# A change to a kernel

A Trainium2 kernel in raw Bass. Each change is traced through the code before it is run; then its result is given, and at the end why.

## The inputs

The reference program's inputs, by name, type and shape:

~~~text
x: float32 [32, 56, 256]
ctx_512: float32 [32, 1500, 64]
L0_xattn_Wq: float32 [2048, 256]
L0_xattn_w_kc_q: float32 [16, 128, 192]
L0_xattn_w_kc_kv: float32 [16, 128, 64]
L0_xattn_W_qr: float32 [16, 192, 64]
L0_xattn_W_kr: float32 [16, 64, 64]
L0_xattn_Wo: float32 [256, 2048]
L0_ffn_gate_weight: float32 [16, 256]
L0_ffn_expert_bias: float32 [16]
L0_ffn_gate_proj: float32 [16, 128, 256]
L0_ffn_up_proj: float32 [16, 128, 256]
L0_ffn_down_proj: float32 [16, 256, 128]
L0_ffn_shared_gate: float32 [128, 256]
L0_ffn_shared_up: float32 [128, 256]
L0_ffn_shared_down: float32 [256, 128]
L1_xattn_Wq: float32 [2048, 256]
L1_xattn_w_kc_q: float32 [16, 128, 192]
L1_xattn_w_kc_kv: float32 [16, 128, 64]
L1_xattn_W_qr: float32 [16, 192, 64]
L1_xattn_W_kr: float32 [16, 64, 64]
L1_xattn_Wo: float32 [256, 2048]
L1_ffn_gate_w: float32 [8, 256]
L1_ffn_w_up: float32 [704, 256]
L1_ffn_w_gate: float32 [704, 256]
L1_ffn_w_down: float32 [256, 704]
L1_ffn_up_A: float32 [8, 16, 256]
L1_ffn_up_B: float32 [8, 704, 16]
L1_ffn_gate_A: float32 [8, 16, 256]
L1_ffn_gate_B: float32 [8, 704, 16]
L1_ffn_down_A: float32 [8, 16, 704]
L1_ffn_down_B: float32 [8, 256, 16]
~~~

## The kernel

This version passes the check below. Parts that the changes do not touch are left out, as marked.

~~~python
from contextlib import ExitStack
import concourse.bass as bass
import numpy as np
from concourse import mybir
ALU = mybir.AluOpType
ACT = mybir.ActivationFunctionType
AX = mybir.AxisListType
F32 = mybir.dt.float32
F32R = mybir.dt.float32r
B, S, L, D = 32, 56, 1500, 256
H, HK, DC, DCQ, DR = 16, 128, 64, 192, 64
BG = 8
G = B // BG
NT = BG * S
NQ = H * S
HQ = NQ // 2
LT, LP = 12, 125
LB = L // 3
KT = D // 128
HALF = DCQ // 2
NMAX = NQ // 128
NPROB = 4
POOL_TILES = 10
E0, TOP0, GRP0 = 16, 4, 4
E1, RANK = 8, 16
I0 = 128
HID = 704
MT = -(-HID // 128)
RT = NT // 112
TR = NT // RT
NEG = -3.0e38
EPS = 1e-5
WSLOT = 4
HSLOT = 3
def head_rows(t):
    return (128 * t + 127) // S
def schedule(layer):
    steps = []
    spin = [0]
    def add(kind, *key, region=None):
        steps.append((kind, key, region))
    def turn():
        spin[0] += 1
        return 3 + (spin[0] - 1) % 3
    def keys(j):
        for c in range(3):
            add("keyT", j, c, region=turn())
    def maxima(j, tiles):
        for t in tiles:
            for c in range(3):
                add("smax", j, t, c, region=turn())
    for h in range(HSLOT - 1):
        add("wsplit", h)
    add("rotate", 0)
    add("mean", 0, region=2)
    add("rope", 0)
    add("var", 0, region=5)
    add("xsplit", 0)
    add("rotate", 1)
    add("rope", 1)
    spin[0] = 0
    keys(0)
    done = 0
    ahead = 2
    for h in range(H + ahead):
        if h + HSLOT - 1 < H:
            add("wsplit", h + HSLOT - 1)
        if layer == 0:
            if h < H:
                add("qwide", h, region=h % 2)
            if 1 <= h <= H:
                add("query", h - 1, region=2)
        elif h < H:
            add("query", h, region=h % 3)
        while done < NMAX and head_rows(done) <= h - ahead:
            maxima(0, [done])
            done += 1
    maxima(0, range(done, NMAX))
    add("maxneg", 0)
    add("maxT", 0, region=turn())
    last = None
    for c in range(3):
        add("kone", 0, c)
    for j in range(BG):
        for t in range(LT):
# ... lines 86 to 95 left out
            if j + 1 < BG:
                if t == 0:
                    keys(j + 1)
                if 2 <= t < NMAX + 2:
                    maxima(j + 1, [t - 2])
                if t == NMAX + 2:
                    add("maxneg", j + 1)
                if t == NMAX + 3:
                    add("maxT", j + 1, region=turn())
            if t == NMAX + 2 and j:
                add("norm", j - 1, region=turn())
            if t == 3 and j + 2 < BG:
                add("rotate", j + 2)
            if t == NMAX + 3 and j + 2 < BG:
                add("rope", j + 2)
    add("mix", *last)
    add("context", BG - 1)
    add("norm", BG - 1, region=turn())
    add("attn", region=0)
    add("mean", 1, region=2)
    add("var", 1, region=5)
    add("route", region=1)
    add("xsplit", 1)
    if layer == 0:
        for i in range(2):
            add("esplit", i)
        add("gateup", 0, region=0)
        add("cwT", region=3)
        for i in range(E0 + 1):
            if i:
                add("gateup", i, region=i % 2)
                add("down", i - 1)
                add("weight", i, region=3 + i % 2)
            if i + 2 <= E0:
                add("esplit", i + 2)
            add("hidden", i)
        add("down", E0)
    else:
        add("lora", region=0)
        add("mask", region=1)
        add("tokw", region=1)
        for m in range(MT):
# ... lines 138 to 146 left out
    def __init__(self, steps, filled, drained):
        self.full, self.empty, self.at, self.before = filled, drained, {}, {}
        used = [0] * len(filled)
        for kind, key, region in steps:
            if region is not None:
                self.before[kind, key] = (region, used[region])
                used[region] += 1
                self.at[kind, key] = (region, used[region])
        self.used = used
    def room(self, eng, kind, *key):
        r, n = self.before[kind, key]
        if n:
            eng.wait_ge(self.empty[r], n)
    def filled(self, kind, *key):
        r, n = self.at[kind, key]
        return self.full[r], n
    def drained(self, kind, *key):
        r, n = self.at[kind, key]
        return self.empty[r], n
    def signal_filled(self, kind, *key):
        return self.full[self.at[kind, key][0]], 1
    def signal_drained(self, kind, *key):
        return self.empty[self.at[kind, key][0]], 1
def rope_tables():
    def table(n, dim):
        inv = (1.0 / 10000.0 ** (np.arange(0, dim, 2, dtype=np.float32) / np.float32(dim))).astype(np.float32)
        f = np.arange(n, dtype=np.float32)[:, None] * inv[None, :]
        return np.repeat(np.sin(f), 2, axis=-1), np.repeat(np.cos(f), 2, axis=-1)
# ... lines 175 to 177 left out
    lay = lambda a: np.tile(a.T, (1, BG))
# ... lines 179 to 182 left out
def before_masks(n):
    return np.tril(np.ones((n, n), np.float32), -1).reshape(1, n * n)
def build_program(nc, a, scratch, out, x_mid):
    top = ExitStack()
    with top:
        def sb(name, shape, dt=F32, stack=top):
            return stack.enter_context(nc.sbuf_tensor(name, shape, dt))
        wide = [top.enter_context(nc.psum_tensor(f"wide{i}", [128, 2, 512], F32)) for i in range(2)]
        single = [top.enter_context(nc.psum_tensor(f"single{i}", [128, 512], F32)) for i in range(4)]
        region = wide + single
# ... lines 193 to 199 left out
        tie4 = sb("tie4", [TR, 16])
        tie8 = sb("tie8", [TR, 64])
        tie16 = sb("tie16", [TR, 256])
        bias0 = sb("bias0", [TR, E0])
        pick = sb("pick", [32 + E0, E0], F32R)
        s_names = ["load", "setup_full", "setup_const"] + [f"setup_copied_{i}" for i in range(2)]
        setup_sems = {n: top.enter_context(nc.semaphore(n)) for n in s_names}
        group_names = (
            [f"filled_{i}" for i in range(6)] + [f"drained_{i}" for i in range(6)]
            + [f"ctx_loaded_{j}" for j in range(1, BG)] + [f"weights_loaded_{i}" for i in range(WSLOT)] + [f"head_loaded_{i}" for i in range(HSLOT)] + ["ffn_loaded", "next_loaded", "stored", "rope_cos", "rope_sin", "rope_done", "keyh", "keyone",
               "centred", "squared", "std", "rstd", "normed", "qcos", "qrot", "qhigh", "mixed", "pool_sum", "dve_sum",
               "maxneg", "shift_loaded", "w_high", "w_low", "x_high", "x_low", "e_high", "e_low", "cw_high", "hid_high", "hid_low", "lora_high", "lora_low",
               "ffn_high", "ffn_low", "gate_up", "recip", "ctx_ready", "route_step", "routed", "gate_act",
               "hid_ready", "down_done", "acc_done", "lora_in", "tok_step",
               "tok_exp", "mask_ready", "lora_acc", "lora_z", "out_ready", "premix"])
        sems = {n: top.enter_context(nc.semaphore(n)) for n in group_names}
        nums = [s.num for s in sems.values()]
        group_range = range(min(nums), max(nums) + 1)
        setup_nums = [s.num for s in setup_sems.values()]
        setup_range = range(min(setup_nums), max(setup_nums) + 1)
        assert len(group_range) == len(nums) and len(setup_range) == len(setup_nums)
        with nc.Block() as block:
            load = setup_sems["load"]
            @block.sync
            def _(sp):
                for dst, name in ((cosk, "cosk"), (sink, "sink")):
                    sp.dma_start(dst[:].rearrange("p a b -> p (a b)"), a[name]).then_inc(load, 16)
                sp.dma_start(ident[:], a["ident"]).then_inc(load, 16)
                for dst, name in ((tie4, "tie4"), (tie8, "tie8"), (tie16, "tie16"), (bias0, "bias")):
                    src = a[name]
                    sp.dma_start(dst[:], src.broadcast_to([TR, src.shape[1]])).then_inc(load, 16)
                sp.wait_ge(load, 7 * 16)
            @block.vector
            def _(dve):
                nc.vector.memset(ones[:], 1.0)
                nc.vector.memset(mean_w[:], 1.0 / D)
                nc.vector.memset(eps[:], EPS)
                nc.vector.memset(pick[:].bitcast(F32), 0.0).then_inc(setup_sems["setup_const"], 1)
                dve.wait_ge(setup_sems["setup_const"], 1)
                dve.wait_ge(load, 7 * 16)
                for r in (0, 32):
                    nc.vector.tensor_copy(pick[r:r + E0, :], ident[r:r + E0, r:r + E0])
        nc.all_engine_barrier(sems_to_clear=setup_range)
        merge_weights(nc, a, scratch, region, setup_sems, setup_range, sb)
        for layer in range(2):
            with ExitStack() as work:
                run_layer(nc, layer, a, scratch, x_mid, out, sems, group_range, setup_sems, setup_range, sb, work,
                          region, mix_acc,
                          dict(ident=ident, ones=ones, mean_w=mean_w, eps=eps, cosk=cosk, sink=sink, tie4=tie4,
                               tie8=tie8, tie16=tie16, bias0=bias0, pick=pick))
def merge_weights(nc, a, scratch, region, sems, sems_range, sb):
    load, full, copied = sems["load"], sems["setup_full"], [sems["setup_copied_0"], sems["setup_copied_1"]]
    banks = [region[0][:, 0, :], region[0][:, 1, :], region[1][:, 0, :], region[1][:, 1, :]] + [region[i][:, :] for i in range(2, 6)]
    def raw_weights(n, stack):
        buf = lambda name, shape: sb(f"{name}_raw{n}", shape, stack=stack)
        r = dict(wq=buf("wq", [128, H, D]), kcq=buf("kcq", [128, H, DCQ]), kckv=buf("kckv", [128, H, DC]),
                 wo=buf("wo", [128, H, D]), wqr=buf("wqr", [DR, H, DCQ]), wkr=buf("wkr", [DR, H, DC]))
        loads = [(r["wqr"][:], a[f"wqr{n}"]), (r["wkr"][:], a[f"wkr{n}"]),
                 (r["wq"][:], a[f"wq{n}"].rearrange("(h k) f -> k h f", k=HK)),
                 (r["kcq"][:], a[f"kcq{n}"].rearrange("h k q -> k h q")),
                 (r["kckv"][:], a[f"kckv{n}"].rearrange("h k d -> k h d")),
                 (r["wo"][:], a[f"wo{n}"].rearrange("(h k) f -> k h f", k=HK))]
        return r, loads
# ... lines 263 to 270 left out
        def place(item):
            kind, h, c = item
            if kind == "wvo":
                p = 64 * (h // (H // 2))
                return m["wvo"][p:p + DC, h % (H // 2), :], (p, p + DC), D
            rows, width = {"w2": (HALF, 2 * DC), "w1": (128, DCQ), "w1t": (HALF, D), "wabs": (128, 2 * DC)}[kind]
            return m[kind][:, c, h, :], (0, rows), width
        with nc.Block() as block:
            @block.sync
            def _(sp):
                for dst, src in loads + later:
                    sp.dma_start(dst, src).then_inc(load, 16)
                for k in range(2):
                    sp.wait_ge(copied[k], (len(items) + 1 - k) // 2)
                for dst, src in stores:
                    sp.dma_start(dst, src).then_inc(load, 16)
                sp.wait_ge(load, 16 * (len(loads) + len(later) + len(stores)))
# ... lines 288 to 312 left out
            def copies(eng, k, copy):
                for i, item in enumerate(items):
                    if i % 2 == k:
                        dst, (p, q), width = place(item)
                        eng.wait_ge(full, i + 1)
                        copy(dst, banks[i % 8][p:q, 0:width]).then_inc(copied[k], 1)
            @block.scalar
            def _(act):
                copies(act, 0, lambda dst, src: nc.scalar.activation(dst, src, ACT.Copy))
            @block.vector
            def _(dve):
                copies(dve, 1, nc.vector.tensor_copy)
# ... lines 325 to 329 left out
            m = {"w1": sb("w1", [128, KT, H, DCQ], stack=stack0), "w2": sb("w2_0", [HALF, 2, H, 2 * DC], stack=stack0),
                 "wvo": sb("wvo_0", [128, H // 2, D], stack=stack0)}
# ... lines 332 to 336 left out
            m = {"w1t": sb("w1t", [HALF, 2, H, D], stack=stack0), "w2": sb("w2_1", [HALF, 2, H, 2 * DC], stack=stack0),
                 "wabs": sb("wabs", [128, KT, H, 2 * DC], stack=stack0), "wvo": sb("wvo_1", [128, H // 2, D], stack=stack0)}
            multiply(1, raw1, m, [], [],
                     [(scratch["wabs"].rearrange("h p (k q) -> p k h q", k=KT), m["wabs"][:]),
                      (scratch["wvo"][1], m["wvo"][:].rearrange("p h f -> p (h f)"))])
def run_layer(nc, layer, a, scratch, x_mid, out, sems, group_range, setup_sems, setup_range, sb, stack, region, mix_acc, c):
    n = str(layer)
    def buf(name, shape, dt=F32):
        return sb(name + n, shape, dt, stack=stack)
    def split_in_place(name, shape):
        with ExitStack() as first_use:
            values = sb(name + "_values" + n, shape, stack=first_use)
        return values, buf(name, shape, F32R)
    NE = E0 if layer == 0 else E1
    w = {"wvo": buf("wvo", [128, H // 2, D]), "router": buf("router", [128, KT, NE])}
    raw = buf("raw", [LP, 2, LT, DC])
    rope_c = buf("rope_c", [LP, LT, DC])
    rope_s = buf("rope_s", [LP, LT, DC])
    kv = buf("kv", [LP, 3, LT, DC])
    kparts = buf("kparts", [128, 2, L], F32R)
    kones = buf("kones", [DC + 1, L], F32R)
    ctx_raw = buf("ctx_raw", [128, 2, HQ])
    recip = buf("recip", [128, HQ])
    ctx_n = buf("ctx_n", [128, BG, HQ])
    maxpart = buf("maxpart", [128, 2, NMAX, 3])
    maxneg = buf("maxneg", [128, 2, NMAX])
    maxrow = buf("maxrow", [NMAX, 2, 128], F32R)
    x_in = buf("x_in", [128, KT, NT])
    x_cen = buf("x_cen", [128, KT, NT])
    x_std = buf("x_std", [128, NT])
    x_rstd = buf("x_rstd", [128, NT])
    x_n = buf("x_n", [128, KT, NT])
    x_res = buf("x_res", [128, KT, NT])
    x_high = buf("x_high", [128, KT, NT], F32R)
    x_low = buf("x_low", [128, KT, NT], F32R)
    if layer == 0:
        cosq = buf("cosq", [HALF, 2, NT])
        sinq = buf("sinq", [HALF, 2, NT])
        w_in, w_low = split_in_place("w_low", [128, HSLOT, KT, DCQ])
        w_high = buf("w_high", [128, HSLOT, KT, DCQ], F32R)
        w2 = buf("w2", [HALF, HSLOT, 2, 2 * DC])
    else:
        w_in, w_low = split_in_place("w_low", [128, HSLOT, KT, 2 * DC])
        w_high = buf("w_high", [128, HSLOT, KT, 2 * DC], F32R)
    with ExitStack() as attention:
        prob = sb("prob" + n, [LP, NPROB, NQ], stack=attention)
        sum_pool = sb("sum_pool" + n, [LP, 2, NQ], stack=attention)
        sum_dve = sb("sum_dve" + n, [LP, NQ], stack=attention)
        qhigh = sb("qhigh" + n, [128, BG, NQ], F32R, stack=attention)
        qlow = sb("qlow" + n, [DC + 1, BG, NQ], F32R, stack=attention)
    if layer == 0:
        qa = prob[0:HALF, 0:2, :].rearrange("p h (a b) -> p h a b", a=2)
        qb = prob[0:HALF, 2:4, :].rearrange("p h (a b) -> p h a b", a=2)
        qr = sum_pool[0:HALF, :, :].rearrange("p h (a b) -> p h a b", a=2)
        gact = buf("gact", [128, 2, NT])
        hid = buf("hid", [128, 2, NT])
        hid_high = buf("hid_high", [128, 2, NT], F32R)
        hid_low = buf("hid_low", [128, 2, NT], F32R)
        cwT = buf("cwT", [32 + E0, NT], F32R)
        x_sq = gact
    else:
        sact = buf("sact", [128, 2, NT])
        hid = buf("hid", [128, 2, 2, NT])
        gate_up = buf("gate_up", [128, 2, NT])
        hsum = buf("hsum", [128, 2, NT])
        x_sq = hid[:, 0, :, :]
        mask_rows = buf("mask_rows", [TR, 2, RT, 128])
        tokmax = buf("tokmax", [128, 2 * BG])
        tokw = buf("tokw", [TR, 2, RT])
        mask = buf("mask", [TR, 2, RT, E1])
        tokm = buf("tokm", [TR, 2, RT, E1])
    score = buf("score", [TR, RT, NE])
    rt1 = buf("rt1", [TR, RT, NE])
    rt2 = buf("rt2", [TR, RT, NE])
    rt3 = buf("rt3", [TR, RT, NE])
# ... lines 412 to 431 left out
        for name, shape in (("upA", [128, KT, 128]), ("gateA", [128, KT, 128]), ("up", [128, KT, HID]), ("gate", [128, KT, HID])):
# ... lines 433 to 451 left out
    R = Regions(steps, [sems[f"filled_{i}"] for i in range(6)], [sems[f"drained_{i}"] for i in range(6)])
    s = sems
    def kdst(j):
        return j % 2
# ... lines 456 to 471 left out
        def _(dve):
            nc.vector.memset(kones[DC:DC + 1, :].bitcast(F32), 1.0)
    nc.all_engine_barrier(sems_to_clear=setup_range)
    with nc.Fori(0, G) as g:
        with nc.Block() as block:
            @block.sync
            def _(sp):
                def weights_of(i):
                    if i >= WSLOT:
                        sp.wait_ge(s["down_done"], i - WSLOT + 1)
                    sp.dma_start(wexp_in[:, i % WSLOT, :], a["experts"][i]).then_inc(s[f"weights_loaded_{i % WSLOT}"], 16)
                sp.dma_start(raw[:, 1, :, :].rearrange("p t d -> p (t d)"), a["ctx"][BG * g + 1]).then_inc(s["ctx_loaded_1"], 16)
                def head_weights(h):
                    sem = s[f"head_loaded_{h % HSLOT}"]
                    if layer == 0:
                        sp.dma_start(w_in[:, h % HSLOT, :, :].rearrange("p k q -> p (k q)"), scratch["w1"][h]).then_inc(sem, 16)
                        sp.dma_start(w2[:, h % HSLOT, :, :].rearrange("p k q -> p (k q)"), scratch["w2"][h]).then_inc(sem, 16)
                    else:
                        sp.dma_start(w_in[:, h % HSLOT, :, :].rearrange("p k q -> p (k q)"), scratch["wabs"][h]).then_inc(sem, 16)
                for h in range(HSLOT):
                    head_weights(h)
                for kind, key, _ in steps:
                    if kind == "query" and key[0] + HSLOT < H:
                        sp.wait_ge(*R.filled("query", key[0]))
                        head_weights(key[0] + HSLOT)
                    if kind == "rope" and key[0] + 2 <= BG:
                        j = key[0] + 2
                        sp.wait_ge(s["rope_done"], key[0] + 1)
                        sem = s[f"ctx_loaded_{j}"] if j < BG else s["next_loaded"]
                        sp.dma_start(raw[:, j % 2, :, :].rearrange("p t d -> p (t d)"), a["ctx"][BG * g + j]).then_inc(sem, 16)
                    if kind == "maxT":
                        j, = key
                        sp.wait_ge(*R.drained("maxT", j))
                        sp.dma_start(qlow[DC:DC + 1, j, :].bitcast(F32), maxrow[:, j % 2, :].bitcast(F32)).then_inc(s["shift_loaded"], 16)
                    if kind == "attn":
                        sp.wait_ge(*R.filled("norm", BG - 1))
                        if layer == 0:
                            for i in range(WSLOT):
                                weights_of(i)
                        for dst, src in ffn_loads:
                            sp.dma_start(dst, src).then_inc(s["ffn_loaded"], 16)
                        sp.wait_ge(*R.drained("attn"))
                        sp.dma_start(x_in[:], x_src[g + 1]).then_inc(s["next_loaded"], 16)
                if layer == 0:
                    for i in range(WSLOT, E0 + 1):
                        weights_of(i)
                sp.wait_ge(s["out_ready"], 2)
                sp.dma_start(x_dst[g], x_cen[:]).then_inc(s["stored"], 16)
                sp.wait_ge(s["next_loaded"], 32)
                sp.wait_ge(s["stored"], 16)
            @block.tensor
            def _(pe):
                def split_product(dst, w_hi, w_lo, x_hi, x_lo, start, stop):
                    pe.matmul(dst, w_hi, x_hi, start=start, stop=False)
                    pe.matmul(dst, w_lo, x_hi, start=False, stop=False)
                    return pe.matmul(dst, w_hi, x_lo, start=False, stop=stop)
                for kind, key, reg in steps:
# ... lines 529 to 543 left out
                    elif kind == "keyT":
                        j, b = key
                        pe.wait_ge(s["rope_done"], j + 1)
                        for i in range(4):
                            mm = pe.transpose(acc[0:DC, i * LP:(i + 1) * LP], kv[:, j % 3, 4 * b + i, :], c["ident"][0:LP, 0:LP])
                        mm.then_inc(*R.signal_filled(kind, *key))
                    elif kind == "qwide":
                        h, = key
                        if h == 0:
                            pe.wait_ge(s["x_low"], 1)
                        pe.wait_ge(s["w_low"], h + 1)
                        for half in range(2):
                            cols = slice(half * HALF, (half + 1) * HALF)
                            for k in range(KT):
                                mm = split_product(acc[0:HALF, half, 0:NT], w_high[:, h % HSLOT, k, cols], w_low[:, h % HSLOT, k, cols],
                                                   x_high[:, k, :], x_low[:, k, :], k == 0, k == KT - 1)
                        mm.then_inc(*R.signal_filled(kind, *key))
                    elif kind == "query":
                        h, = key
                        dst = acc[:, 0, 0:NT] if reg < 2 else acc[:, 0:NT]
                        if layer == 0:
                            pe.wait_ge(s["qrot"], 2 * (h + 1))
                            for half in range(2):
                                mm = pe.matmul(dst, w2[:, h % HSLOT, half, :], qr[:, h % 2, half, :], start=(half == 0), stop=(half == 1))
                        else:
                            if h == 0:
                                pe.wait_ge(s["x_low"], 1)
                            pe.wait_ge(s["w_low"], h + 1)
                            for k in range(KT):
                                mm = split_product(dst, w_high[:, h % HSLOT, k, :], w_low[:, h % HSLOT, k, :],
                                                   x_high[:, k, :], x_low[:, k, :], k == 0, k == KT - 1)
                        mm.then_inc(*R.signal_filled(kind, *key))
                    elif kind == "smax":
                        j, t, b = key
                        if b == 0:
                            pe.wait_ge(*R.drained("query", head_rows(t)))
                            if t == 0:
                                for i in range(3):
# ... lines 582 to 589 left out
                    elif kind == "score":
                        j, t = key
                        if t == 0:
                            pe.wait_ge(s["shift_loaded"], 16 * (j + 1))
                            pe.wait_ge(*R.drained("query", H - 1))
                        pe.wait_ge(s["keyone"], 3 * j + t // 4 + 1)
                        cols = slice(t * LP, (t + 1) * LP)
                        for half in range(2):
# ... lines 598 to 603 left out
                    elif kind == "mix":
# ... lines 605 to 607 left out
                        if t == 0 and not j:
                            last = H - 1 if layer == 0 else max(h for h in range(H) if h % 3 == 2)
                            pe.wait_ge(*R.drained("query", last))
                        pe.wait_ge(*R.drained("score", j, t))
                        for half in range(2):
# ... lines 613 to 622 left out
                    elif kind == "attn":
                        pe.wait_ge(s["ctx_ready"], BG)
                        for m in range(KT):
                            for i in range(H // 2):
# ... lines 627 to 636 left out
                    elif kind == "gateup" and layer == 0:
                        i, = key
                        if i == 0:
                            pe.wait_ge(s["x_low"], 2)
                        pe.wait_ge(s["e_low"], i + 1)
                        for half in range(2):
# ... lines 643 to 668 left out
                    elif kind == "lora":
                        pe.wait_ge(s["x_low"], 2)
                        pe.wait_ge(s["ffn_low"], 2)
                        for half, name in enumerate(("upA", "gateA")):
# ... lines 673 to 689 left out
                    elif kind == "gateup":
                        m, slot = key
                        M = min(128, HID - m * 128)
# ... lines 693 to 705 left out
                    elif kind == "down":
                        m, = key
                        M = min(128, HID - m * 128)
# ... lines 709 to 727 left out
            def _(act):
                for kind, key, reg in steps:
                    if reg is not None:
                        acc = region[reg]
                    if kind == "var":
                        act.wait_ge(*R.filled(kind, *key))
                        if key[0]:
                            act.wait_ge(s["rstd"], 1)
                        nc.scalar.activation(x_std[:], acc[:, 0:NT], ACT.Sqrt, bias=c["eps"][:, 0:1]).then_inc(*R.signal_drained(kind, *key))
                    elif kind == "wsplit":
                        h, = key
                        act.wait_ge(s[f"head_loaded_{h % HSLOT}"], (32, 16)[layer] * (h // HSLOT + 1))
                        nc.scalar.activation(w_high[:, h % HSLOT, :, :], w_in[:, h % HSLOT, :, :], ACT.Copy).then_inc(s["w_high"], 1)
                    elif kind == "xsplit":
                        act.wait_ge(s["normed"], key[0] + 1)
                        nc.scalar.activation(x_high[:], x_n[:], ACT.Copy).then_inc(s["x_high"], 1)
                    elif kind == "esplit":
                        i, = key
                        act.wait_ge(s[f"weights_loaded_{i % WSLOT}"], 16 * (i // WSLOT + 1))
                        nc.scalar.activation(wexp_high[:, i % WSLOT, :], wexp_in[:, i % WSLOT, :], ACT.Copy).then_inc(s["e_high"], 1)
                    elif kind == "hidden":
                        i, = key
                        act.wait_ge(*R.drained("gateup", i))
                        if i >= 2:
                            act.wait_ge(s["down_done"], i - 1)
                        nc.scalar.activation(hid_high[:, i % 2, :], hid[:, i % 2, :], ACT.Copy).then_inc(s["hid_high"], 1)
                    elif kind == "cwT":
                        act.wait_ge(*R.filled(kind))
                        nc.scalar.activation(cwT[0:E0, :], acc[0:E0, 0:NT], ACT.Copy).then_inc(s["cw_high"], 1)
                    elif kind == "attn" and layer == 1:
                        act.wait_ge(s["ffn_loaded"], 16 * len(ffn_loads))
                        for name in split_names:
                            nc.scalar.activation(w[name + "_high"][:], w[name + "_in"][:], ACT.Copy).then_inc(s["ffn_high"], 1)
# ... lines 761 to 765 left out
                    elif kind == "keyT":
                        j, b = key
                        cols = slice(b * LB, (b + 1) * LB)
                        act.wait_ge(*R.filled(kind, *key))
                        nc.scalar.activation(kparts[0:DC, kdst(j), cols], acc[0:DC, 0:LB], ACT.Copy).then_inc(s["keyh"], 1)
                    elif kind == "kone":
                        j, b = key
                        cols = slice(b * LB, (b + 1) * LB)
                        act.wait_ge(s["keyh"], 3 * j + b + 1)
                        if j:
                            act.wait_ge(*R.filled("score", j - 1, 4 * b + 3))
                        nc.scalar.activation(kones[0:DC, cols], kparts[0:DC, kdst(j), cols].bitcast(F32), ACT.Copy).then_inc(s["keyone"], 1)
                    elif kind == "query":
                        h, = key
# ... lines 780 to 783 left out
                    elif kind == "maxT":
                        j, = key
                        act.wait_ge(*R.filled(kind, *key))
                        if j >= 2:
                            act.wait_ge(s["shift_loaded"], 16 * (j - 1))
                        nc.scalar.activation(maxrow[:, j % 2, :], acc[0:NMAX, 0:128], ACT.Copy).then_inc(*R.signal_drained(kind, *key))
                    elif kind == "score":
                        j, t = key
                        n_ = j * LT + t
                        act.wait_ge(*R.filled(kind, *key))
                        if n_ >= NPROB:
                            act.wait_ge(s["premix"], n_ - NPROB + 1)
                            jo, to = divmod(n_ - NPROB, LT)
                            if to < POOL_TILES:
                                act.wait_ge(s["pool_sum"], (POOL_TILES - 1) * jo + max(1, to))
                            else:
                                act.wait_ge(s["dve_sum"], (LT - POOL_TILES) * jo + max(1, to - POOL_TILES))
                        nc.scalar.activation(prob[:, n_ % NPROB, :].rearrange("p (a b) -> p a b", a=2), acc[0:LP, :, 0:HQ], ACT.Exp)\
                            .then_inc(*R.signal_drained(kind, *key))
# ... lines 803 to 815 left out
                    elif kind == "gateup" and layer == 0:
                        i, = key
                        act.wait_ge(*R.filled(kind, *key))
                        if i >= 2:
                            act.wait_ge(*R.drained(kind, i - 2))
                        nc.scalar.activation(gact[:, i % 2, :], acc[:, 0, 0:NT], ACT.Silu).then_inc(s["gate_act"], 1)
                    elif kind == "gateup":
                        m, slot = key
                        M = min(128, HID - m * 128)
# ... lines 825 to 832 left out
                        nc.scalar.activation(sact[0:M, slot, :], gate_src, ACT.Silu).then_inc(s["gate_act"], 1)
            @block.gpsimd
            def _(pool):
                for kind, key, reg in steps:
                    if kind == "wsplit":
                        h, = key
                        w_slot = w_low[:, h % HSLOT, :, :]
                        pool.wait_ge(s["w_high"], h + 1)
                        nc.gpsimd.tensor_tensor(w_slot, w_in[:, h % HSLOT, :, :], w_high[:, h % HSLOT, :, :].bitcast(F32), ALU.subtract).then_inc(s["w_low"], 1)
                    elif kind == "esplit":
                        i, = key
                        w_slot = wexp_low[:, i % WSLOT, :]
                        pool.wait_ge(s["e_high"], i + 1)
                        nc.gpsimd.tensor_tensor(w_slot, wexp_in[:, i % WSLOT, :], wexp_high[:, i % WSLOT, :].bitcast(F32), ALU.subtract).then_inc(s["e_low"], 1)
                    elif kind == "attn" and layer == 1:
                        for i, name in enumerate(split_names):
                            pool.wait_ge(s["ffn_high"], i + 1)
                            nc.gpsimd.tensor_tensor(w[name][:], w[name + "_in"][:], w[name + "_high"][:].bitcast(F32), ALU.subtract)\
                                .then_inc(s["ffn_low"], 1)
                    elif kind == "rotate":
                        j, = key
                        if j:
                            pool.wait_ge(s["rope_done"], j)
                        if 1 <= j:
                            pool.wait_ge(s[f"ctx_loaded_{j}"], 16)
                        r = raw[:, j % 2, :, :]
                        hd = DC // 2
                        nc.gpsimd.tensor_tensor(rope_s[:, :, 0:hd], r[:, :, hd:DC], c["sink"][:, :, 0:hd], ALU.mult).then_inc(s["rope_sin"], 1)
                        nc.gpsimd.tensor_tensor(rope_s[:, :, hd:DC], r[:, :, 0:hd], c["sink"][:, :, hd:DC], ALU.mult).then_inc(s["rope_sin"], 1)
                    elif kind == "qwide":
                        h, = key
                        pool.wait_ge(s["qcos"], h + 1)
                        pool.wait_ge(*R.drained("qwide", h))
                        if h >= 2:
                            pool.wait_ge(*R.filled("query", h - 2))
                        for half in range(2):
                            nc.gpsimd.tensor_tensor(qr[:, h % 2, half, :], qa[:, h % 2, half, :], qb[:, h % 2, 1 - half, :], ALU.add)\
                                .then_inc(s["qrot"], 1)
                    elif kind == "mix":
                        j, t = key
                        if 1 <= t < POOL_TILES:
                            pool.wait_ge(*R.drained("score", j, t))
                            n_ = j * LT + t
                            dst = sum_pool[:, j % 2, :]
                            if t == 1:
                                if j >= 2:
                                    pool.wait_ge(s["dve_sum"], (LT - POOL_TILES) * (j - 1))
                                first_in = prob[:, (n_ - 1) % NPROB, :]
                            else:
                                pool.wait_ge(s["pool_sum"], (POOL_TILES - 1) * j + t - 1)
                                first_in = dst
                            nc.gpsimd.tensor_tensor(dst, first_in, prob[:, n_ % NPROB, :], ALU.add).then_inc(s["pool_sum"], 1)
                    elif kind == "gateup" and layer == 1 and key[1] == 1:
                        m, _ = key
                        M = min(128, HID - m * 128)
                        pool.wait_ge(s["hid_ready"], 2 * (m + 1))
                        if m >= 2:
                            pool.wait_ge(s["down_done"], m - 1)
                        nc.gpsimd.tensor_tensor(hsum[0:M, m % 2, :], hid[0:M, m % 2, 0, :], hid[0:M, m % 2, 1, :], ALU.add)\
                            .then_inc(s["acc_done"], 1)
            @block.vector
            def _(dve):
                V = nc.vector
                forks = [0]
                def then(ins):
                    forks[0] += 1
                    ins.then_inc(s["route_step"], 1)
                    dve.wait_ge(s["route_step"], forks[0])
                def ranks(v, groups, width, tie, dst):
                    shape = [TR, groups, width, width]
                    gt = cmp1[:, 0:groups * width * width].rearrange("p (g a b) -> p g a b", g=groups, a=width)
                    eq = cmp2[:, 0:groups * width * width].rearrange("p (g a b) -> p g a b", g=groups, a=width)
                    other = v.unsqueeze(2).broadcast_to(shape)
                    own = v.unsqueeze(3).broadcast_to(shape)
                    V.tensor_tensor(gt, other, own, ALU.is_gt)
                    then(V.tensor_tensor(eq, other, own, ALU.is_equal))
                    flat_eq = cmp2[:, 0:groups * width * width].rearrange("p (g x) -> p g x", g=groups)
                    then(V.tensor_tensor(flat_eq, flat_eq, tie[:].unsqueeze(1).broadcast_to([TR, groups, width * width]), ALU.mult))
                    then(V.tensor_tensor(gt, gt, eq, ALU.add))
                    then(V.tensor_reduce(dst, gt, AX.X, ALU.add))
                for kind, key, reg in steps:
                    if reg is not None:
                        acc = region[reg]
                    if kind == "rope":
                        j, = key
                        r = raw[:, j % 2, :, :]
                        if j:
                            dve.wait_ge(s[f"ctx_loaded_{j}"], 16)
                            dve.wait_ge(s["rope_done"], j)
                        V.tensor_tensor(rope_c[:], r, c["cosk"][:], ALU.mult).then_inc(s["rope_cos"], 1)
                        dve.wait_ge(s["rope_cos"], j + 1)
                        dve.wait_ge(s["rope_sin"], 2 * (j + 1))
                        if j >= 3:
                            dve.wait_ge(s["premix"], LT * (j - 2))
                        V.tensor_tensor(kv[:, j % 3, :, :], rope_c[:], rope_s[:], ALU.add).then_inc(s["rope_done"], 1)
                    elif kind == "mean":
                        src = x_in if key[0] == 0 else x_res
                        dve.wait_ge(*R.filled(kind, *key))
                        V.tensor_tensor(x_cen[:], src[:], acc[:, 0:NT].unsqueeze(1).broadcast_to([128, KT, NT]), ALU.subtract)\
                            .then_inc(*R.signal_drained(kind, *key))
                        dve.wait_ge(*R.drained(kind, *key))
                        V.tensor_tensor(x_sq[:], x_cen[:], x_cen[:], ALU.mult).then_inc(s["squared"], 1)
                    elif kind == "var":
                        dve.wait_ge(*R.drained(kind, *key))
                        V.reciprocal(x_rstd[:], x_std[:]).then_inc(s["rstd"], 1)
                        dve.wait_ge(s["rstd"], key[0] + 1)
                        if key[0]:
                            dve.wait_ge(*R.filled("query", H - 1))
                        V.tensor_tensor(x_n[:], x_cen[:], x_rstd[:].unsqueeze(1).broadcast_to([128, KT, NT]), ALU.mult).then_inc(s["normed"], 1)
                    elif kind == "keyT":
                        j, b = key
                        cols = slice(b * LB, (b + 1) * LB)
                        dve.wait_ge(s["keyh"], 3 * j + b + 1)
                        V.tensor_tensor(kparts[DC:2 * DC, kdst(j), cols], acc[0:DC, 0:LB], kparts[0:DC, kdst(j), cols].bitcast(F32), ALU.subtract)\
                            .then_inc(*R.signal_drained(kind, *key))
                    elif kind == "xsplit":
                        dve.wait_ge(s["x_high"], key[0] + 1)
                        V.tensor_tensor(x_low[:], x_n[:], x_high[:].bitcast(F32), ALU.subtract).then_inc(s["x_low"], 1)
                    elif kind == "cwT":
                        dve.wait_ge(s["cw_high"], 1)
                        V.tensor_tensor(cwT[32:32 + E0, :], acc[0:E0, 0:NT], cwT[0:E0, :].bitcast(F32), ALU.subtract).then_inc(*R.signal_drained(kind))
                    elif kind == "hidden":
                        i, = key
                        dve.wait_ge(s["hid_high"], i + 1)
                        V.tensor_tensor(hid_low[:, i % 2, :], hid[:, i % 2, :], hid_high[:, i % 2, :].bitcast(F32), ALU.subtract).then_inc(s["hid_low"], 1)
                    elif kind == "qwide":
                        h, = key
# ... lines 960 to 972 left out
                    elif kind == "smax":
                        j, t, b = key
                        dve.wait_ge(*R.filled(kind, *key))
                        V.tensor_reduce(maxpart[:, j % 2, t, b:b + 1], acc[:, 0:LB], AX.X, ALU.max).then_inc(*R.signal_drained(kind, *key))
                    elif kind == "maxneg":
                        j, = key
                        if j >= 2:
                            dve.wait_ge(*R.filled("maxT", j - 2))
                        for b in range(3):
                            dve.wait_ge(*R.drained("smax", j, NMAX - 1, b))
                        V.tensor_reduce(maxneg[:, j % 2, :], maxpart[:, j % 2, :, :], AX.X, ALU.max, negate=True).then_inc(s["maxneg"], 1)
                    elif kind == "mix":
                        j, t = key
# ... lines 986 to 1052 left out
                    elif kind == "tokw":
# ... lines 1054 to 1057 left out
                        wide_max = per_batch.unsqueeze(3).broadcast_to([128, 2, BG, S])
                        V.tensor_reduce(per_batch, v, AX.X, ALU.max).then_inc(s["tok_step"], 1)
                        dve.wait_ge(s["tok_step"], 1)
                        V.tensor_tensor(t4, v, wide_max, ALU.subtract).then_inc(s["tok_step"], 1)
# ... lines 1062 to 1094 left out
                    elif kind == "gateup":
                        m, slot = key
                        M = min(128, HID - m * 128)
# ... lines 1098 to 1128 left out
def kernel(**inputs):
    import concourse.bacc as bacc
    from concourse.bass_utils import run_bass_kernel_spmd
    def arr(x):
        return np.ascontiguousarray(np.asarray(x))
# ... lines 1134 to 1151 left out
    def expert(gate, up, down):
        parts = [m.T.reshape(KT, 128, I0).transpose(1, 0, 2).reshape(128, KT * I0) for m in (gate, up)]
        return np.concatenate(parts + [down.T], axis=1)
# ... lines 1155 to 1167 left out
    for name, v in d.items():
        arrays["in_" + name] = np.ascontiguousarray(v)
        aps[name] = nc.dram_tensor("in_" + name, v.shape, mybir.dt.from_np(v.dtype), kind="ExternalInput").ap()
    out = nc.dram_tensor("out_x", [G, 128, KT, NT], F32, kind="ExternalOutput").ap()
    x_mid = nc.dram_tensor("x_mid", [G + 1, 128, KT, NT], F32).ap()
    scratch = {name: nc.dram_tensor(name + "_merged", shape, F32).ap() for name, shape in (
# ... lines 1174 to 1179 left out
~~~

## The check

Each version is built for the chip and then run in the instruction-level simulator with its race detector on. The run must end, and the outputs must be finite and agree with the reference within bounds. A version can fail by a data race, a semaphore race, a deadlock, NaN or inf, wrong values, a read of memory that it has not written, or a refusal by the build. The simulator fills memory that was never written with NaN and refuses most reads of bytes that still belong to an earlier tile. The race detector takes semaphore waits and drains, with what follows from them, as order. Queue order serves between TensorE's matmuls and transposes, except in the row-tile case below; on another engine it does not order a compute instruction's write after an earlier compute instruction's read, whatever the distance. It also counts as data races, when nothing orders them, two engines on one PSUM bank and 32-partition quadrant, reads included; two matmuls from different row tiles of one tiling mode into one bank and quadrant; and two Pool instructions in which different Q7 cores both read or both write the same 16 partitions, the cores being counted from each operand's start partition. A wait on an engine's compute instruction covers its earlier compute instructions. Most reads of SBUF or PSUM bytes last written under another tensor's name are refused, padding included.

## Change 1, to the kernel above

~~~diff
--- before.py
+++ after.py
@@ -31,7 +31,8 @@
 NEG = -3.0e38
 EPS = 1e-5
 WSLOT = 4
-HSLOT = 3
+HSLOTS = (4, 6)
+SPLIT_AHEAD = 2
 def head_rows(t):
     return (128 * t + 127) // S
 def schedule(layer):
@@ -49,7 +50,7 @@
         for t in tiles:
             for c in range(3):
                 add("smax", j, t, c, region=turn())
-    for h in range(HSLOT - 1):
+    for h in range(SPLIT_AHEAD):
         add("wsplit", h)
     add("rotate", 0)
     add("mean", 0, region=2)
@@ -61,15 +62,15 @@
     spin[0] = 0
     keys(0)
     done = 0
-    ahead = 2
+    ahead = 3 if layer == 0 else 2
     for h in range(H + ahead):
-        if h + HSLOT - 1 < H:
-            add("wsplit", h + HSLOT - 1)
+        if h + SPLIT_AHEAD < H:
+            add("wsplit", h + SPLIT_AHEAD)
         if layer == 0:
             if h < H:
                 add("qwide", h, region=h % 2)
-            if 1 <= h <= H:
-                add("query", h - 1, region=2)
+            if 2 <= h < H + 2:
+                add("query", h - 2, region=2)
         elif h < H:
             add("query", h, region=h % 3)
         while done < NMAX and head_rows(done) <= h - ahead:
@@ -102,11 +103,10 @@
                     add("maxneg", j + 1)
                 if t == NMAX + 3:
                     add("maxT", j + 1, region=turn())
-            if t == NMAX + 2 and j:
+            if t == 1 and j:
                 add("norm", j - 1, region=turn())
-            if t == 3 and j + 2 < BG:
+            if t == NMAX + 3 and j + 2 < BG:
                 add("rotate", j + 2)
-            if t == NMAX + 3 and j + 2 < BG:
                 add("rope", j + 2)
     add("mix", *last)
     add("context", BG - 1)
@@ -114,8 +114,8 @@
     add("attn", region=0)
     add("mean", 1, region=2)
     add("var", 1, region=5)
+    add("xsplit", 1)
     add("route", region=1)
-    add("xsplit", 1)
     if layer == 0:
         for i in range(2):
             add("esplit", i)
@@ -124,8 +124,8 @@
         for i in range(E0 + 1):
             if i:
                 add("gateup", i, region=i % 2)
+                add("weight", i, region=3 + i % 2)
                 add("down", i - 1)
-                add("weight", i, region=3 + i % 2)
             if i + 2 <= E0:
                 add("esplit", i + 2)
             add("hidden", i)
@@ -206,7 +206,7 @@
         setup_sems = {n: top.enter_context(nc.semaphore(n)) for n in s_names}
         group_names = (
             [f"filled_{i}" for i in range(6)] + [f"drained_{i}" for i in range(6)]
-            + [f"ctx_loaded_{j}" for j in range(1, BG)] + [f"weights_loaded_{i}" for i in range(WSLOT)] + [f"head_loaded_{i}" for i in range(HSLOT)] + ["ffn_loaded", "next_loaded", "stored", "rope_cos", "rope_sin", "rope_done", "keyh", "keyone",
+            + [f"ctx_loaded_{j}" for j in range(1, BG)] + [f"weights_loaded_{i}" for i in range(WSLOT)] + [f"head_loaded_{i}" for i in range(max(HSLOTS))] + [f"second_loaded_{i}" for i in range(HSLOTS[0])] + ["ffn_loaded", "next_loaded", "stored", "rope_cos", "rope_sin", "rope_done", "keyh", "keyone",
                "centred", "squared", "std", "rstd", "normed", "qcos", "qrot", "qhigh", "mixed", "pool_sum", "dve_sum",
                "maxneg", "shift_loaded", "w_high", "w_low", "x_high", "x_low", "e_high", "e_low", "cw_high", "hid_high", "hid_low", "lora_high", "lora_low",
                "ffn_high", "ffn_low", "gate_up", "recip", "ctx_ready", "route_step", "routed", "gate_act",
@@ -343,11 +343,12 @@
     n = str(layer)
     def buf(name, shape, dt=F32):
         return sb(name + n, shape, dt, stack=stack)
-    def split_in_place(name, shape):
+    def split_in_place(name, shape, where=stack):
         with ExitStack() as first_use:
             values = sb(name + "_values" + n, shape, stack=first_use)
-        return values, buf(name, shape, F32R)
+        return values, sb(name + n, shape, F32R, stack=where)
     NE = E0 if layer == 0 else E1
+    HSLOT = HSLOTS[layer]
     w = {"wvo": buf("wvo", [128, H // 2, D]), "router": buf("router", [128, KT, NE])}
     raw = buf("raw", [LP, 2, LT, DC])
     rope_c = buf("rope_c", [LP, LT, DC])
@@ -376,8 +377,9 @@
         w_high = buf("w_high", [128, HSLOT, KT, DCQ], F32R)
         w2 = buf("w2", [HALF, HSLOT, 2, 2 * DC])
     else:
-        w_in, w_low = split_in_place("w_low", [128, HSLOT, KT, 2 * DC])
-        w_high = buf("w_high", [128, HSLOT, KT, 2 * DC], F32R)
+        with ExitStack() as making_queries:
+            w_in, w_low = split_in_place("w_low", [128, HSLOT, KT, 2 * DC], making_queries)
+            w_high = sb("w_high" + n, [128, HSLOT, KT, 2 * DC], F32R, stack=making_queries)
     with ExitStack() as attention:
         prob = sb("prob" + n, [LP, NPROB, NQ], stack=attention)
         sum_pool = sb("sum_pool" + n, [LP, 2, NQ], stack=attention)
@@ -482,18 +484,22 @@
                     sp.dma_start(wexp_in[:, i % WSLOT, :], a["experts"][i]).then_inc(s[f"weights_loaded_{i % WSLOT}"], 16)
                 sp.dma_start(raw[:, 1, :, :].rearrange("p t d -> p (t d)"), a["ctx"][BG * g + 1]).then_inc(s["ctx_loaded_1"], 16)
                 def head_weights(h):
-                    sem = s[f"head_loaded_{h % HSLOT}"]
-                    if layer == 0:
-                        sp.dma_start(w_in[:, h % HSLOT, :, :].rearrange("p k q -> p (k q)"), scratch["w1"][h]).then_inc(sem, 16)
-                        sp.dma_start(w2[:, h % HSLOT, :, :].rearrange("p k q -> p (k q)"), scratch["w2"][h]).then_inc(sem, 16)
-                    else:
-                        sp.dma_start(w_in[:, h % HSLOT, :, :].rearrange("p k q -> p (k q)"), scratch["wabs"][h]).then_inc(sem, 16)
+                    source = scratch["w1" if layer == 0 else "wabs"][h]
+                    sp.dma_start(w_in[:, h % HSLOT, :, :].rearrange("p k q -> p (k q)"), source).then_inc(s[f"head_loaded_{h % HSLOT}"], 16)
+                def second_weights(h):
+                    sp.dma_start(w2[:, h % HSLOT, :, :].rearrange("p k q -> p (k q)"), scratch["w2"][h]).then_inc(s[f"second_loaded_{h % HSLOT}"], 16)
                 for h in range(HSLOT):
                     head_weights(h)
+                if layer == 0:
+                    for h in range(HSLOT):
+                        second_weights(h)
                 for kind, key, _ in steps:
-                    if kind == "query" and key[0] + HSLOT < H:
+                    if kind == ("qwide", "query")[layer] and key[0] + HSLOT < H:
+                        sp.wait_ge(*R.filled(kind, key[0]))
+                        head_weights(key[0] + HSLOT)
+                    if kind == "query" and layer == 0 and key[0] + HSLOT < H:
                         sp.wait_ge(*R.filled("query", key[0]))
-                        head_weights(key[0] + HSLOT)
+                        second_weights(key[0] + HSLOT)
                     if kind == "rope" and key[0] + 2 <= BG:
                         j = key[0] + 2
                         sp.wait_ge(s["rope_done"], key[0] + 1)
@@ -563,6 +569,7 @@
                         dst = acc[:, 0, 0:NT] if reg < 2 else acc[:, 0:NT]
                         if layer == 0:
                             pe.wait_ge(s["qrot"], 2 * (h + 1))
+                            pe.wait_ge(s[f"second_loaded_{h % HSLOT}"], 16 * (h // HSLOT + 1))
                             for half in range(2):
                                 mm = pe.matmul(dst, w2[:, h % HSLOT, half, :], qr[:, h % 2, half, :], start=(half == 0), stop=(half == 1))
                         else:
@@ -736,7 +743,7 @@
                         nc.scalar.activation(x_std[:], acc[:, 0:NT], ACT.Sqrt, bias=c["eps"][:, 0:1]).then_inc(*R.signal_drained(kind, *key))
                     elif kind == "wsplit":
                         h, = key
-                        act.wait_ge(s[f"head_loaded_{h % HSLOT}"], (32, 16)[layer] * (h // HSLOT + 1))
+                        act.wait_ge(s[f"head_loaded_{h % HSLOT}"], 16 * (h // HSLOT + 1))
                         nc.scalar.activation(w_high[:, h % HSLOT, :, :], w_in[:, h % HSLOT, :, :], ACT.Copy).then_inc(s["w_high"], 1)
                     elif kind == "xsplit":
                         act.wait_ge(s["normed"], key[0] + 1)
@@ -839,6 +846,9 @@
                         w_slot = w_low[:, h % HSLOT, :, :]
                         pool.wait_ge(s["w_high"], h + 1)
                         nc.gpsimd.tensor_tensor(w_slot, w_in[:, h % HSLOT, :, :], w_high[:, h % HSLOT, :, :].bitcast(F32), ALU.subtract).then_inc(s["w_low"], 1)
+                    elif kind == "xsplit" and layer == 0 and key[0] == 1:
+                        pool.wait_ge(s["x_high"], 2)
+                        nc.gpsimd.tensor_tensor(x_low[:], x_n[:], x_high[:].bitcast(F32), ALU.subtract).then_inc(s["x_low"], 1)
                     elif kind == "esplit":
                         i, = key
                         w_slot = wexp_low[:, i % WSLOT, :]
@@ -946,8 +956,9 @@
                         V.tensor_tensor(kparts[DC:2 * DC, kdst(j), cols], acc[0:DC, 0:LB], kparts[0:DC, kdst(j), cols].bitcast(F32), ALU.subtract)\
                             .then_inc(*R.signal_drained(kind, *key))
                     elif kind == "xsplit":
-                        dve.wait_ge(s["x_high"], key[0] + 1)
-                        V.tensor_tensor(x_low[:], x_n[:], x_high[:].bitcast(F32), ALU.subtract).then_inc(s["x_low"], 1)
+                        if layer == 1 or key[0] == 0:
+                            dve.wait_ge(s["x_high"], key[0] + 1)
+                            V.tensor_tensor(x_low[:], x_n[:], x_high[:].bitcast(F32), ALU.subtract).then_inc(s["x_low"], 1)
                     elif kind == "cwT":
                         dve.wait_ge(s["cw_high"], 1)
                         V.tensor_tensor(cwT[32:32 + E0, :], acc[0:E0, 0:NT], cwT[0:E0, :].bitcast(F32), ALU.subtract).then_inc(*R.signal_drained(kind))
~~~

### Trace

1. The diff, hunk by hunk.
 - Constants: `HSLOT = 3` becomes `HSLOTS = (4, 6)` and `SPLIT_AHEAD = 2`.
 - `schedule`: `wsplit` leads by 2. Layer 0 `query` moves to h-2 in region 2, and `ahead` is 3 there.
 - `norm(j-1)` moves to t==1, and `rotate(j+2)` moves to t==10 beside `rope(j+2)`.
 - `xsplit 1` goes before `route`, and `weight` before `down`.
 - Semaphores: `head_loaded_0..5` and new `second_loaded_0..3`.
 - `split_in_place` gains a stack argument. In layer 1, `w_low` and `w_high` live on `making_queries`, closed before `attention` opens.
 - SP: w1/wabs and w2 loads are separate. PE `query` waits on `second_loaded`, and ACT `wsplit` waits 16 per use.
 - Pool does the layer 0 `x_low` of xsplit 1, and DVE skips it.

2. Semaphore count. Groups: 6+6+7+4+6+4 = 33. Named ones: 8+11+13+8+5+6 = 51. With 5 setup semaphores that makes 89, below the 256 on the core that the Trainium skill's big-picture page gives, of which some are reserved.

3. Layer 0 head weights, slots of 4. SP loads heads 0..3. For head 4 it waits on `R.filled("qwide", 0)`, then writes `w_in` slot 0. Are earlier readers done? PE `qwide 0` waited for `w_low >= 1`. Pool signalled that after reading `w_in`, and Pool had waited for `w_high >= 1`. The filled signal therefore covers the ACT and Pool reads and the PE reads of `w_low` and `w_high`. Head 4's `wsplit` waits for `head_loaded_0 >= 32`, which is 16*(4//4+1). The last load is head 15, after `qwide 11`, and it brings slot 3 to 64. Each semaphore has one load in flight, since head h+4 waits on head h's consumer. This chain holds.

4. `w2`: head 4 is loaded after `filled("query", 0)`. PE `query 4` waits for `second_loaded_0 >= 32`. The four first loads use four semaphores, so no completion count mixes. The wait sits directly before the matmul that reads w2.

5. Layer 0 query delay. At h=2 PE runs `qwide 2`, then `query 0`. Pool's `qwide 2` part waits for `filled("query", 0)` before it writes `qr` slot 0, and PE issues `query 0` without needing Pool's head 2 work. Is there a cycle at h=3? `query 1` needs `qrot >= 4`, from Pool's head 1, whose `h >= 2` wait does not exist. At the end, h=17 gives `query 15`, and the loop runs to H+ahead-1 = 18. For `smax`, `head_rows(done) <= h-3` while `query h-2` is already issued, so the queried head precedes it. The DVE lines that write `qa` and `qb` are left out, so their slot waits are not judged.

6. `rotate` beside `rope`. Pool's `rotate 2` waits for `rope_done >= 2` and `ctx_loaded_2`. DVE's `rope 2` waits for `rope_sin >= 6`, which follows from Pool. Pool reaches it after earlier `mix` steps, and DVE reaches `rope 2` after the same steps in schedule order. `rope_s` is overwritten only after `rope_done`. No cycle appears. `norm` at t==1 depends on where `context(j-1)` is added, and those schedule lines are left out.

7. `x_low` on Pool, layer 0. It waits for `x_high >= 2`, which follows ACT's wait for `normed >= 2`, and that follows DVE's wait on `filled("query", H-1)`. PE's earlier `x_low` reads in `qwide` are thus finished. Both inputs and the output are SBUF, legal for Pool. DVE's xsplit is skipped for exactly this case, so `x_low` still reaches 2 once. `weight` and `down` swap order, but their bodies are mostly left out.

8. Space. Layer 0 grows by 1536+1536+1024 = 4096 bytes per partition. The base buffers are partly left out, so the total cannot be formed. Layer 1 reuses space, which leads to the next question.

9. Does anything use the layer 1 `w_*` bytes while they are live? `making_queries` closes right after `w_high`. `w_low` takes 6*2*128*4 = 6144 bytes, and `w_high` another 6144. Set the start of `w_low` to offset 0. `split_in_place` itself depends on a closed stack's bytes being given out again, so the next tensor starts at 0.
 - `prob`: 4*896*4 = 14336 bytes, over both tensors. It is written by ACT `score`, after `filled("score")`. PE issued that after all its query matmuls, and those waited for `w_low`, so every read and load precedes it. This overlap is ordered in time.

10. The `attention` stack also closes, and the later `buf` calls start again at its base, now offset 0 rather than past the weights.
 - `sact` [128,2,448] is 3584 bytes: 0..3584.
 - `hid` [128,2,2,448] is 7168 bytes: 3584..10752.
 - `x_sq = hid[:, 0, :, :]` is 3584..7168.
 - Weight slots are 2*128*4 = 1024 bytes. `x_sq` covers the upper half of `w_in` slot 3 (3072..4096), slots 4 and 5 (4096..6144), and `w_high` slot 0 (6144..7168).
 Before the change these bytes lay over `prob`, unused at that moment.

11. Is `x_sq` used while the weights are live? In the first mean step DVE runs `V.tensor_tensor(x_sq[:], x_cen[:], x_cen[:], ALU.mult)` after only `filled("mean", 0)` and its own drained signal. `mean 0` precedes every query. Meanwhile SP issues `for h in range(HSLOT): head_weights(h)` with HSLOT = 6 at the block's start, with no wait on `squared`. Loads of heads 3, 4 and 5 write 3072..6144.

12. Can an order be found between them? DVE's printed waits for the mean lead back to PE's mean matmul over `x_in`. SP's six loads signal only `head_loaded_*`, awaited only by ACT's `wsplit`. ACT `wsplit 3` comes at h=1 of the query loop, after `mean 0`. PE's mean lines are left out, but its matmuls read `x_in`, and the printed consumer of `head_loaded_*` is ACT's `wsplit`. So the DMA writes and the DVE write of one region are unordered in either direction.

13. The same holds for ACT: `wsplit 0` writes `w_high` slot 0 after `head_loaded_0 >= 16`, while DVE writes `x_sq` over 6144..7168. ACT's next cross-engine wait is after that write, and DVE waits on no `w_high`. This is a second write-write conflict, met at the start of layer 1.

14. What follows if the writes only land badly? If `x_sq` lands after the loads, `wsplit 3` would read `w_in` bytes last written as `hid`. If a load lands between the square and its PE read, PE would read foreign bytes. Both reads come after the conflicting writes, so they rank behind the race.

15. Weighing. The layer 0 changes close on their printed waits, apart from left-out lines. The layer 1 overlap of `x_sq` with `w_in` slots 3..5 and `w_high` slot 0 has no ordering on any schedule, and the second of two writes exposes it before any read. The forecast is a data race in SBUF at the first group of layer 1; a refused read of another tensor's bytes is the next possibility.

Verdict before the run: it fails with a data race (chance of passing: 6 in 100).

### Result

The version failed with a data race.

~~~text
RaceCondition: Single-core race (core 0)
WRITE(hid1) without proper synchronization with prior op READ(w_high1) which is Pool instruction #625, but this WRITE is only synchronized with Pool instructions through #624.
Prior Instruction I-8295 :  PL TensorTensor wait:S[w_high]>=1 out=[dt.float32r@w_low1_set:[[1536, 128], [1, 256]]] in=[dt.float32@w_low_values1_set:[[1536, 128], [1, 256]], dt.float32@w_high1_set:[[1536, 128], [1, 256]]] op=AluOpType.subtract  update:S[w_low]++1
Current Instruction I-8603 : DVE TensorTensor wait:S[drained_2]>=1 out=[dt.float32@hid1_set:[[1792, 128], [1, 896]]] in=[dt.float32@x_cen1_set:[[896, 128], [1, 896]], dt.float32@x_cen1_set:[[896, 128], [1, 896]]] op=AluOpType.mult  update:S[squared]++1
~~~

## Trying a fix

Step 13 of the trace found it: `hid1` is `x_sq`, bytes 3584..7168, and slot 0 of `w_high1` is 6144..7168. Pool #625 is the `w_low` subtract that reads this slot; DVE I-8603 waits only for `drained_2`. `hsum`, at 14336..17920, clears all weights.

~~~diff
--- before.py
+++ after.py
@@ -402,5 +402,5 @@
         gate_up = buf("gate_up", [128, 2, NT])
         hsum = buf("hsum", [128, 2, NT])
-        x_sq = hid[:, 0, :, :]
+        x_sq = hsum
         mask_rows = buf("mask_rows", [TR, 2, RT, 128])
         tokmax = buf("tokmax", [128, 2 * BG])
~~~

`w_low` and `w_high` end at 12288, so neither the loads nor the splits touch the new `x_sq`, which has the same shape and adds no bytes. It lies over slot 0 of `sum_pool`, idle at mean 0 and likely consumed before mean 1. Pool's later `hsum` write follows `hid_ready`, likely behind PE's read of the squares. Left-out users of `hsum` and a second hidden fault in layer 1 are the remaining risks. Chance of passing: 86 in 100.

The patched version passed the check.

The run confirms that squaring into `hsum` passes the check; it was not run on a chip. The patch cures the fault: `x_sq` leaves the weights' bytes, no wait is added, and change 1 stays whole. "`hid1` is `x_sq`" is loose: `x_sq` is its first half, `hid1` being 3584..10752. Both uses of "likely" in the forecast were guesses at left-out lines.

## Why change 1 failed

The deciding rule comes from the check: a write must be ordered after an earlier read on another engine, by semaphore waits or drains and what follows from them. Previously the layer 1 split weights had their own layer-long bytes, and `hid` lay over `prob`, idle at that moment.

A chip would be harmed too: the Trainium skill's big-picture page says engines run in parallel and are ordered only by semaphores. A late square overwrites weights that PE's `query` 0 has yet to read; an early one can be overwritten before the variance matmul reads it (not run).

The trace in hindsight. Steps 10 and 13 decided it: the layout puts `x_sq` over `w_high` slot 0, and "DVE waits on no `w_high`". Step 13 paired the square with ACT's write; the message names Pool's read of the same slot, so the fault is the same and the reported pair differs. One clause is false: step 15 says that the second write exposes the overlap "before any read", but the message sets the square against a read.

Step 12's DMA conflict with slots 3 to 5 was not reported; the patched version lacks it, as `x_sq` has left `hid`. Steps 5, 6, 7 and 12 leaned partly on left-out lines. The patched version keeps the query delay, the `norm` move and the `weight` order, which settles those doubts for the check, as it does the layer 0 space doubt.

To carry over. When a buffer's lifetime is shortened by closing its stack, lay out in bytes every tensor allocated afterwards, aliases included, and check that each stretch of its use in the loop body is ordered wholly before or wholly after the use of the freed tensors on the same bytes, their loads and other writes included. A scratch alias such as `x_sq` may be used long before its host buffer's main use.
